# A change to a kernel

A Trainium2 kernel in raw Bass. Each change is traced through the code before it is run; then its result is given, and at the end why.

## The inputs

From the reference program:

~~~python
kernel_name = 'mk_vit_tower_d1_tok_img768_r4_17024e'
~~~

The reference program's inputs, by name, type and shape:

~~~text
x: float32 [16, 3, 96, 96]
L0_tok_ln_weight: float32 [3840]
L0_tok_ln_bias: float32 [3840]
L0_tok_proj_weight: float32 [192, 3840]
L0_tok_proj_bias: float32 [192]
L0_attn_w_qkv: float32 [192, 2304]
L0_attn_scale: float32 [12]
L0_attn_w_out: float32 [768, 192]
L0_attn_b_out: float32 [192]
L0_ffn_Ws: float32 [192, 9]
L0_ffn_bs: float32 [9]
L0_ffn_W1: float32 [9, 192, 768]
L0_ffn_b1: float32 [9, 768]
L0_ffn_W2: float32 [9, 768, 192]
L0_ffn_b2: float32 [9, 192]
~~~

## The kernel

This version passes the check below. Parts that the changes do not touch are left out, as marked.

~~~python
import numpy as np
import concourse.bass as bass
from concourse import mybir
from contextlib import ExitStack
B, C, IMG, PATCH, SIDE = 16, 3, 96, 16, 6
N = SIDE * SIDE
TOK = B * N
D = 192
DH = D // 2
XL = 8
PIX = C * PATCH * 2
HALO = 4 * C * PATCH // XL
ROWS = PIX + HALO
SHIFTS = 5
PATCH_DIM = PATCH * PATCH * C * SHIFTS
HEADS, HD = 12, 64
INNER = HEADS * HD
HP = HEADS // 2
KEEP = int(N * 0.75)
assert N - 1 - KEEP == 8
PAIRS = B // 2
PT = 2 * N
EXP, FF = 9, 768
FM = FF // 128
P = 128
TT = (TOK + P - 1) // P
GS = 64
GROUPS = (TOK + (EXP - 1) * (GS - 1)) // GS
TILES = (GROUPS + 1) // 2
SLOTS = TILES * P
STEPS = (TOK + GS - 1) // GS
# ... lines 32 to 37 stand in the diff
CONST = {}
_at = 0
for _n, _w in (("ident", P), ("upper", P), ("diag", N), ("diag_out", N), ("tri", 64), ("iota", EXP),
               ("steps", 8 * STEPS), ("group", 2 * TILES), ("spare", TT), ("token", TT), ("count", XL)):
    CONST[_n] = (_at, _at + _w)
    _at += _w
CONST_W = _at
def constants():
# ... lines 46 to 60 left out
    cnt = np.ones((C, PATCH, PATCH))
# ... lines 62 to 68 left out
def build(nc, xk, pk, ph, lnw, lnb, pb, wqkv, scale, wout, bout, ws, bs, w1, b1, w2, b2, b1c, consts, out):
# ... lines 70 to 77 left out
    with ExitStack() as ctx:
        def sb(name, shape, dt=fp32):
            return ctx.enter_context(nc.sbuf_tensor(name, shape, dt))
        def sem(name):
            return ctx.enter_context(nc.semaphore(name))
        A_W = 2 * EXP * FF + EXP * FM * D
# ... lines 84 to 92 left out
        pw = take(SHIFTS * XL * D, "p (f s d) -> p f s d", f=SHIFTS, s=XL)
        weff = take(XL * D, "p (s d) -> p s d", s=XL)
        sq = take(XL * TOK, "p (s n) -> p s n", s=XL)
        xsum = take(TOK, "p (a n) -> p a n", a=1)
        sqsum = take(TOK, "p (a n) -> p a n", a=1)
        assert at <= A_W, (at, A_W)
        w1a = region[:, 0:EXP * FF].rearrange("p (e f) -> p e f", e=EXP)
        w1b = region[:, EXP * FF:2 * EXP * FF].rearrange("p (e f) -> p e f", e=EXP)
        w2s = region[:, 2 * EXP * FF:A_W].rearrange("p (e m d) -> p e m d", e=EXP, m=FM)
        cst = sb("cst", [P, CONST_W])
        def const(n, p0=0, p1=P):
            return cst[p0:p1, CONST[n][0]:CONST[n][1]]
        ones = sb("ones", [P, P])
# ... lines 106 to 112 stand in the diff
        ws_s = sb("ws_s", [DH, 2, EXP])
        b2_s = sb("b2_s", [EXP, D])
        b1_s = sb("b1_s", [P, FM])
        scq = sb("scq", [P, HP])
        bias = sb("bias", [P, D])
# ... lines 118 to 126 left out
        xnT = hnT
        qT = sb("qT", [P, HP, TOK + 64])[:, :, :]
        kT = sb("kT", [P, HP, TOK])
        oT = kT
        hcT = oT[:, :, :]
        work = sb("work", [P, 6912])
# ... lines 133 to 145 left out
        se = take2(N, "p (h n) -> p h n", h=1)
        rowm = take2(HEADS, "p (h n) -> p h n", h=HEADS)
        sums = take2(HEADS, "p (h n) -> p h n", h=HEADS)
        inv = take2(HEADS, "p (h n) -> p h n", h=HEADS)
        pblk = [sb(f"pblk{i}", [P, HEADS, P]) for i in range(2)]
# ... lines 151 to 156 stand in the diff
        xT = [take2(2 * P, "p (k n) -> p k n", k=2) for _ in range(2)]
        hs = [take2(FF, "p (m n) -> p m n", m=FM) for _ in range(2)]
        hT = [take2(FF, "p (m n) -> p m n", m=FM) for _ in range(2)]
        ys = [take2(D, "p (a d) -> p a d", a=1) for _ in range(2)]
        ag = [take2(D, "p (a d) -> p a d", a=1) for _ in range(2)]
        acc = take2(TT * D, "p (t d) -> p t d", t=TT)
        cT = take2(TT * P, "p (t n) -> p t n", t=TT)
        wb1 = [wq_all[:, i * 2 * FF:(i + 1) * 2 * FF].rearrange("p (k f) -> p k f", k=2) for i in range(2)]
        qflat = qT.rearrange("p m n -> p (m n)")
        wb2 = [qflat[:, i * FM * D:(i + 1) * FM * D].rearrange("p (m d) -> p m d", m=FM) for i in range(2)]
        lg = sb("lg", [P, TT, EXP])
# ... lines 168 to 177 left out
        ome = sb("ome", [P, TT, 1])
# ... lines 179 to 198 left out
        ps = ctx.enter_context(nc.psum_tensor("ps", [P, 8, 512], fp32))
        x_in = [sem(f"x_in{i}") for i in range(4)]
        lnw_in, cst_in, ph_in, wq_in, wo_in, small_in = (sem(f"{n}_in") for n in (
            "lnw", "cst", "halo_w", "wqkv", "wout", "small"))
        pw_in = [sem(f"pw_in{f}") for f in range(SHIFTS)]
        w1_in, w2_in, wc_in = sem("w1_in"), sem("w2_in"), sem("common_w_in")
        set_up, pads, zeroed = sem("ones_set"), sem("pads_zeroed"), sem("blocks_zeroed")
# ... lines 206 to 214 stand in the diff
            "qk_mm", "v_mm", "s_mm", "pT_mm", "av_mm"))
        qk_ev, v_ev, d_ev, t_ev, o_ev = (sem(n) for n in (
            "qk_ev", "v_ev", "dots_ev", "pT_ev", "oT_ev"))
        top8, dropped, se_sum, se_done, logit, rmax, shifted, expd, summed, invd, probs = (sem(n) for n in (
            "top8", "dropped", "se_sum", "se_done", "logits_ready", "row_max", "shifted", "exp_done",
            "row_sum", "row_inv", "probs_ready"))
        zeros_out = sem("zero_rows_written")
        om_mm, h2_done, lg_mm, lg_ev, le_exp, route, oh_done, rank_mm, cm_done, cT_mm, cT_ev = (
            sem(n) for n in ("out_mm", "h2_done", "router_mm", "router_ev", "router_exp", "route",
                             "onehot", "rank_mm", "mix_done", "mixT_mm", "mixT_ev"))
        lsub, slots_done, pf_done, texp_done, scattered = (sem(n) for n in (
            "logits_less_max", "slots_done", "earlier_tokens", "tile_expert", "scattered"))
        c1_mm, c1_ev, c2_mm, b2_mm, acc_a, acc_b = (sem(n) for n in (
            "common1_mm", "common1_ev", "common2_mm", "b2_mm", "acc_a", "acc_b"))
        xg_in = [sem(f"xg_in{i}") for i in range(2)]
        xT_mm, xT_ev, f1_mm, f1_ev, f2T_mm, f2T_ev, f2_mm, y_ev = (sem(n) for n in (
            "xT_mm", "xT_ev", "up_mm", "gelu_done", "hT_mm", "hT_ev2", "down_mm", "y_ev"))
# ... lines 232 to 239 stand in the diff
        block = ctx.enter_context(nc.Block())
        @block.sync
        def _(sp):
            sp.dma_start(cst[:, :], consts).then_inc(cst_in, 16)
            for i in range(4):
                sp.dma_start(xs[0:ROWS, 2 * i:2 * i + 2], xk[:, 2 * i:2 * i + 2]).then_inc(x_in[i], 16)
            sp.dma_start(lnw_s[0:ROWS], lnw).then_inc(lnw_in, 16)
            sp.dma_start(lnb_s[0:ROWS], lnb).then_inc(lnw_in, 16)
            for f in range(SHIFTS):
                sp.dma_start(pw[0:PIX, f], pk[:, f]).then_inc(pw_in[f], 16)
# ... lines 250 to 257 stand in the diff
            sp.dma_start(b1_s[:, :], b1c).then_inc(small_in, 16)
            sp.dma_start(wq_s[:, :, :], wqkv).then_inc(wq_in, 16)
            sp.dma_start(wo_s[:, :, :], wout).then_inc(wo_in, 16)
            sp.wait_ge(empty_set, 2)
            for i in range(2):
                sp.dma_start(xg_dram[i * SLOTS // 2:(i + 1) * SLOTS // 2, :]
                             .rearrange("(p a) d -> p (a d)", p=P), empty.rearrange("p a d -> p (a d)"))\
                    .then_inc(zeros_out, 16)
            sp.dma_start(acc_dram[TOK:TOK + 1, :], empty[0:1, 0, 0:D]).then_inc(zeros_out, 16)
            sp.wait_ge(proj_mm, TT)
            sp.dma_start(w1a[0:DH, 0], w1[0:DH, 0]).then_inc(wc_in, 16)
            sp.dma_start(w1b[0:DH, 0], w1[DH:D, 0]).then_inc(wc_in, 16)
            sp.dma_start(w2s[:, 0], w2[:, 0]).then_inc(wc_in, 16)
            sp.dma_start(w1a[0:DH, 1:EXP], w1[0:DH, 1:EXP]).then_inc(w1_in, 16)
            sp.dma_start(w1b[0:DH, 1:EXP], w1[DH:D, 1:EXP]).then_inc(w1_in, 16)
            sp.dma_start(w1b[DH:DH + 1, :], b1).then_inc(w1_in, 16)
            sp.dma_start(w2s[:, 1:EXP], w2[:, 1:EXP]).then_inc(w2_in, 16)
            sp.wait_ge(scattered, 16 * TT)
            def load_tile(s):
                wait(sp, xT_mm, s - 1)
                sp.dma_start(xg[s % 2][:, 0, :], xg_dram[s * P:(s + 1) * P, 0:D]).then_inc(xg_in[s % 2], 16)
# ... lines 279 to 282 left out
            for t in range(TT):
                sp.wait_ge(acc_b, t + 1)
                for to in (acc_dram, out):
                    sp.dma_start(to[t * P:t * P + rows(t), :], acc[0:rows(t), t, :]).then_inc(stored, 16)
            for s in range(2, TILES):
                load_tile(s)
            sp.wait_ge(rows_out, 16 * TILES)
        @block.tensor
        def _(pe):
            pe.wait_ge(set_up, 2)
            pe.wait_ge(xsum_done, XL)
# ... lines 294 to 298 left out
            for f in range(SHIFTS):
                pe.wait_ge(pw_in[f], 16)
                if f == 0:
                    pe.wait_ge(ph_in, 16)
                n = ROWS if f == 0 else PIX
                for s in range(XL):
                    o = 32 * (s % 4)
                    mm = nc.tensor.matmul(ps[o:o + 32, 2, 0:D],
                                          lnb_s[0:n, f * XL + s:f * XL + s + 1].broadcast_to([n, 32]),
# ... lines 308 to 313 stand in the diff
            nc.tensor.matmul(ps[:, 0, 0:D], ones[0:1, :], rowv[0:1, 0:D], start=True, stop=False)
            nc.tensor.matmul(ps[:, 0, 0:D], thirty2[:, :], bias4[:, :], start=False, stop=True)\
# ... lines 316 to 321 stand in the diff
                    mm = nc.tensor.transpose(ps[0:DH, bank, k * P:k * P + rows(t)],
                                             hn[0:rows(t), t, k * DH:(k + 1) * DH],
                                             const("ident", 0, rows(t))[:, 0:rows(t)])
                mm.then_inc(hT_mm, 1)
            for t in range(TT):
                if t == 4:
                    pe.wait_ge(h_done, 1)
                for s in range(XL):
                    mm = nc.tensor.matmul(ps[0:rows(t), PROJ_BANK[t], 0:D],
                                          xc[0:ROWS, s, t * P:t * P + rows(t)], weff[0:ROWS, s, :],
# ... lines 332 to 341 stand in the diff
                        pe.wait_ge(bias_ev, 1)
                    if t == 4:
                        pe.wait_ge(hT_ev, 1)
                    transposes(t - 2, t - 1, (7, 0)[t % 2])
            pe.wait_ge(hT_ev, 2)
            transposes(3, 4, 0)
            pe.wait_ge(wq_in, 16)
            def qk(half_, m):
                for which in range(2):
                    n = (half_ * HP + m) * 2 + which
                    wait(pe, qk_ev, n - 3)
                    for k in range(2):
                        mm = nc.tensor.matmul(ps[:, (2, 3, 0, 1)[n % 4], 0:288],
# ... lines 355 to 357 left out
                    mm.then_inc(qk_mm, 1)
            def probs_T(s):
                pe.wait_ge(probs, 2 * s + 2)
                for c, bank in enumerate((0, 1, 7)):
                    for g in range(4):
                        mm = nc.tensor.transpose(ps[:, bank, g * P:(g + 1) * P],
                                                 pblk[s % 2][:, 4 * c + g, :], const("ident"))
                    mm.then_inc(t_mm, 1)
            def av(s):
                pe.wait_ge(v_ev, s + 1)
                wait(pe, o_ev, s)
                pe.wait_ge(t_ev, 3 * s + 3)
                for m in range(HP):
                    for odd in range(2):
                        mm = nc.tensor.matmul(ps[64 * odd:64 * odd + 64, 6, m * PT:(m + 1) * PT],
                                              vv[s % 2][:, 2 * m + odd, :], pT[:, odd * HP + m, :, :],
                                              start=True, stop=True)
                mm.then_inc(av_mm, 1)
            def values(s):
                wait(pe, v_ev, s)
                for c in range(2):
                    for k in range(2):
                        for b in range(2):
                            c0 = s * PT + b * N
                            mm = nc.tensor.matmul(ps[64 * b:64 * b + 64, 2 + c, 0:384], hnT[:, k, c0:c0 + 64],
                                                  wq_s[:, k, 2 * INNER + c * 384:2 * INNER + (c + 1) * 384],
                                                  start=(k == 0), stop=(k == 1))
                mm.then_inc(v_mm, 1)
            def dots(s):
                wait(pe, d_ev, 2 * s)
                for m in range(HP):
                    for b in range(2):
                        c0 = s * PT + b * N
                        for odd in range(2):
                            o = 64 * odd
                            mm = nc.tensor.matmul(ps[64 * b:64 * b + 64, 4 + odd, m * N:(m + 1) * N],
                                                  qT[o:o + 64, m, c0:c0 + 64], kT[o:o + 64, m, c0:c0 + N],
                                                  start=True, stop=True)
                mm.then_inc(s_mm, 1)
            pe.wait_ge(hT_ev, 3)
            qk(0, 0)
            transposes(4, 5, 7)
# ... lines 400 to 415 stand in the diff
                    dots(s)
# ... lines 417 to 470 stand in the diff
                            (ps[:, 6, 0:TT * 8], ones[:, :], pf[:, 0:TT, :], False, True),
                            (ps[:, 6, TT * 8:TT * 8 + 8], ones[:, :], pf[:, TT, :], True, True)):
                        mm = nc.tensor.matmul(to, table, rhs, start=first, stop=last)
                    mm.then_inc(rank_mm, 1)
            pe.wait_ge(cm_done, 2)
# ... lines 476 to 498 stand in the diff
                wait(pe, xT_ev, s - 1)
                for k in range(2):
                    mm = nc.tensor.transpose(ps[0:DH, (4, 7)[par], k * P:(k + 1) * P],
                                             xg[par][:, 0, k * DH:(k + 1) * DH], const("ident"))
                mm.then_inc(xT_mm, 1)
            def up(s):
# ... lines 505 to 507 left out
                pe.wait_ge(wb1_ready, s + 1)
                wait(pe, f1_ev, s)
                for c in range(2):
                    cols = slice(c * 384, (c + 1) * 384)
                    for k, (n, w) in enumerate(((DH, w1a), (DH + 1, w1b))):
                        nc.tensor.matmul(ps[0:GS, c, 0:384], xT[par][0:n, k, 0:GS],
                                         w[0:n, bass.ds(e, 1), cols], start=(k == 0), stop=(k == 1))
                        mm = nc.tensor.matmul(ps[GS:P, c, 0:384], xT[par][0:n, k, GS:P],
                                              wb1[par][0:n, k, cols], start=(k == 0), stop=(k == 1))
                mm.then_inc(f1_mm, 1)
            def hidden_T(s):
                pe.wait_ge(f1_ev, s + 1)
                wait(pe, f2T_ev, s)
                for m in range(FM):
                    mm = nc.tensor.transpose(ps[:, 2 + m // 3, m % 3 * P:(m % 3 + 1) * P], hs[s % 2][:, m, :],
                                             const("ident"))
                mm.then_inc(f2T_mm, 1)
            def down(s):
# ... lines 526 to 528 left out
                pe.wait_ge(wb2_ready, s + 1)
                wait(pe, y_ev, s - 1)
                for m in range(FM):
                    nc.tensor.matmul(ps[0:GS, 5 + par, 0:D], hT[par][:, m, 0:GS], w2s[:, bass.ds(e, 1), m, :],
                                     start=(m == 0), stop=(m == FM - 1))
# ... lines 534 to 542 stand in the diff
                if s + 2 < TILES:
                    tile_T(s + 2)
                if s >= 1:
                    down(s - 1)
# ... lines 547 to 549 left out
        def _(dve):
            nc.vector.memset(ones[:, :], 1.0).then_inc(set_up, 1)
            nc.vector.memset(half[:, :], -0.5).then_inc(set_up, 1)
            nc.vector.memset(thirty2[:, :], 1 / 32)
# ... lines 554 to 556 left out
            nc.vector.memset(lg[:, :, :], 0.0).then_inc(pads, 1)
            cnt = const("count", 0, ROWS)
            dve.wait_ge(cst_in, 16)
            for s in range(XL):
# ... lines 561 to 565 left out
                else:
                    dve.wait_ge(xsum_done, s)
                    nc.vector.scalar_tensor_tensor(out=xsum[0:ROWS, 0, :], in0=xs[0:ROWS, s, :],
                                                   scalar=cnt[:, s:s + 1], in1=xsum[0:ROWS, 0, :],
                                                   op0=ALU.mult, op1=ALU.add).then_inc(xsum_done, 1)
            for half_ in range(2):
                dve.wait_ge(mean_mm, half_ + 1)
                c0 = half_ * 288
                nc.vector.scalar_tensor_tensor(
                    out=xc[0:ROWS, :, c0:c0 + 288],
                    in0=ps[0:ROWS, half_:half_ + 1, 0:288].broadcast_to([ROWS, XL, 288]),
                    scalar=-1.0 / PATCH_DIM, in1=xs[0:ROWS, :, c0:c0 + 288], op0=ALU.mult, op1=ALU.add)\
                    .then_inc(xc_done, 1)
            dve.wait_ge(first_w, XL)
            for f in range(1, SHIFTS):
# ... lines 581 to 604 stand in the diff
            nc.vector.tensor_scalar(var[:, 0:4, 0], ps[:, 3, 0:4], 1.0 / PATCH_DIM, EPS, ALU.mult, ALU.add)
            nc.vector.tensor_scalar(var[0:64, 4:5, 0], ps[0:64, 3, 4:5], 1.0 / PATCH_DIM, EPS,
                                    ALU.mult, ALU.add).then_inc(var_ev, 1)
            dve.wait_ge(rs_done, 2)
            chain = 0
            def norm(t, which, chain):
                n = rows(t)
# ... lines 612 to 618 left out
            def normed(t, which):
                n = rows(t)
                dve.wait_ge(rl_done, which * TT + t + 1)
                nc.vector.tensor_scalar(hn[0:n, t, 0:D], h[0:n, t, :], mv[0:n, t, 0:1], rl[0:n, t, :],
                                        ALU.subtract, ALU.mult).then_inc(hn_done, 1)
            dve.wait_ge(bias_ev, 1)
            for t in range(TT):
                n = rows(t)
                dve.wait_ge(proj_mm, t + 1)
                nc.vector.scalar_tensor_tensor(out=h[0:n, t, :], in0=ps[0:n, PROJ_BANK[t], 0:D],
                                               scalar=rs[0:n, t, :], in1=bias[0:n, :], op0=ALU.mult,
                                               op1=ALU.add).then_inc(h_done, 1)
                dve.wait_ge(h_done, t + 1)
                chain = norm(t, 0, chain)
# ... lines 633 to 638 stand in the diff
                for odd in range(2):
                    nc.vector.scalar_tensor_tensor(
                        out=dd[:, odd * HP:(odd + 1) * HP, ::-1],
                        in0=ps[:, 4 + odd, 0:HP * N].rearrange("p (m n) -> p m n", m=HP), scalar=-1.0,
                        in1=const("diag").unsqueeze(1).broadcast_to([P, HP, N]), op0=ALU.mult, op1=ALU.add)\
                        .then_inc(d_ev, 1)
                dve.wait_ge(d_ev, 2 * s + 2)
                nc.vector.tensor_reduce(sraw[:, 0, :], dd.rearrange("p h n -> p n h"), axis=AX.X,
                                        op=ALU.add).then_inc(se_sum, 1)
# ... lines 648 to 666 left out
            def row_sums(s, par):
                dve.wait_ge(expd, s + 1)
                nc.vector.tensor_reduce(sums[:, :, 0:1], ee[par], axis=AX.X, op=ALU.add).then_inc(summed, 1)
                dve.wait_ge(summed, s + 1)
                wait(dve, probs, 2 * s)
# ... lines 672 to 678 left out
            drop(0, 0)
            pair(1, 1)
            with dve.Fori(1, PAIRS // 2) as i:
                for par in range(2):
# ... lines 683 to 688 stand in the diff
                nc.vector.tensor_tensor(out=h[0:n, t, :], in0=ps[0:n, 2 + t % 2, 0:D], in1=h[0:n, t, :],
                                        op=ALU.add).then_inc(h2_done, 1)
                dve.wait_ge(h2_done, t + 1)
                chain = norm(t, 1, chain)
# ... lines 693 to 695 left out
            for i in range(2):
                ins = nc.vector.memset(xT[i][DH:DH + 1, 1, :], 1.0)
            ins.then_inc(set_up, 1)
            n_route = 0
            def link(ins):
                nonlocal n_route
                n_route += 1
# ... lines 703 to 711 stand in the diff
            for t in range(TT):
                ins = nc.vector.max(out=mx8[:, t, :], in_=lg[:, t, :])
            link(ins)
            for t in range(TT):
                ins = nc.vector.max_index(out=ix8[:, t, :], in_max=mx8[:, t, :], in_values=lg[:, t, :])
            link(ins)
            link(nc.vector.tensor_copy(ixf[:, :, :], ix8[:, :, 0:1]))
            nc.vector.tensor_tensor(out=oh[:, :, :], in0=ixf[:, :, :].broadcast_to([P, TT, EXP]),
                                    in1=const("iota").unsqueeze(1).broadcast_to([P, TT, EXP]),
# ... lines 721 to 736 left out
            nc.vector.tensor_copy(cmix[:, :, 0:1], ome[:, :, :]).then_inc(cm_done, 1)
# ... lines 738 to 750 left out
            link(nc.vector.tensor_tensor(out=rb[:, :, :],
                                         in0=ps[:, 6, 0:TT * 8].rearrange("p (t e) -> p t e", e=8),
                                         in1=base[:, :, :].broadcast_to([P, TT, 8]), op=ALU.add))
            link(nc.vector.tensor_tensor(out=rb2[:, :, :], in0=rb[:, :, :], in1=oh[:, :, 1:EXP], op=ALU.mult))
            nc.vector.tensor_tensor(out=spare[:, :, 0], in0=oh[:, :, 0], in1=const("spare"), op=ALU.mult)
            link(nc.vector.tensor_reduce(slot[:, :, :], rb2[:, :, :], axis=AX.X, op=ALU.add))
            link(nc.vector.tensor_tensor(out=slot_s[:, :, :], in0=slot[:, :, :], in1=spare[:, :, :], op=ALU.add))
            nc.vector.tensor_copy(hn[:, :, D], pr[:, :, 0]).then_inc(slots_done, 1)
            nc.vector.tensor_copy(hn[:, :, D + 1], const("token")).then_inc(slots_done, 1)
            nc.vector.tensor_copy(idx_s[:, :], slot_s[:, :, 0]).then_inc(slots_done, 1)
            link(nc.vector.tensor_tensor(
                out=tge[:, :, :], in0=const("group", 0, 1).unsqueeze(2).broadcast_to([1, 2 * TILES, 8]),
                in1=cum[0:1, :, :].rearrange("p e o -> p o e").broadcast_to([1, 2 * TILES, 8]), op=ALU.is_ge))
# ... lines 764 to 782 stand in the diff
                for k, (n, w) in enumerate(((DH, w1a), (DH + 1, w1b))):
                    ins = nc.vector.tensor_copy(wb1[s % 2][0:n, k, :], w[0:n, bass.ds(e, 1), :])
                ins.then_inc(wb1_ready, 1)
            def second_down(s):
                e = dve.value_load(texi[0:1, 2 * s + 1:2 * s + 2], min_val=1, max_val=EXP - 1)
                wait(dve, f2_mm, s - 1)
                nc.vector.tensor_copy(wb2[s % 2], w2s[:, bass.ds(e, 1), :, :]).then_inc(wb2_ready, 1)
            def xT_out(s):
                dve.wait_ge(xT_mm, s + 1)
                wait(dve, f1_mm, s - 1)
                nc.vector.tensor_copy(xT[s % 2][0:DH], ps[0:DH, (4, 7)[s % 2], 0:2 * P]
                                      .rearrange("p (k n) -> p k n", k=2)).then_inc(xT_ev, 1)
            def hT_out(s):
                dve.wait_ge(f2T_mm, s + 1)
                wait(dve, f2_mm, s - 1)
                nc.vector.tensor_copy(hT[s % 2].rearrange("p (c m) n -> p c (m n)", c=2), ps[:, 2:4, 0:384])\
                    .then_inc(f2T_ev, 1)
            def y_out(s):
# ... lines 801 to 803 left out
                wait(dve, rows_out, 16 * (s - 1))
                nc.vector.scalar_tensor_tensor(out=ys[par][:, 0, :], in0=ps[:, 5 + par, 0:D],
                                               scalar=meta[:, s, 0:1], in1=ag[par][:, 0, :], op0=ALU.mult,
                                               op1=ALU.add).then_inc(y_ev, 1)
            dve.wait_ge(texp_done, 1)
            dve.wait_ge(w1_in, 48)
            dve.wait_ge(w2_in, 16)
# ... lines 811 to 820 stand in the diff
                    xT_out(s + 2)
                if s >= 1:
                    y_out(s - 1)
                hT_out(s)
# ... lines 825 to 828 left out
        def _(act):
            act.wait_ge(lnw_in, 32)
            act.wait_ge(pw_in[0], 16)
            act.wait_ge(ph_in, 16)
            for s in range(XL):
                nc.scalar.activation(weff[0:ROWS, s, :], pw[0:ROWS, 0, s, :], ACT.Copy,
                                           scale=lnw_s[0:ROWS, s:s + 1]).then_inc(first_w, 1)
# ... lines 836 to 841 stand in the diff
                nc.scalar.activation(to[:, :, t * P:t * P + n],
                                     ps[0:DH, bank, 0:2 * P].rearrange("p (k n) -> p k n", k=2)[:, :, 0:n],
                                     ACT.Copy).then_inc(hT_ev, 1)
            for t in range(TT):
                hT_out(t, t, (7, 0)[t % 2], hnT)
            act.wait_ge(small_in, 16 * 7)
            for half_ in range(2):
                for m in range(HP):
                    for which in range(2):
                        n = (half_ * HP + m) * 2 + which
                        act.wait_ge(qk_mm, n + 1)
                        nc.scalar.activation((qT, kT)[which][:, m, half_ * 288:half_ * 288 + 288],
                                             ps[:, (2, 3, 0, 1)[n % 4], 0:288], ACT.Copy,
                                             scale=(scq[:, m:m + 1], 1.0)[which]).then_inc(qk_ev, 1)
            def v_out(s, par):
                act.wait_ge(v_mm, s + 1)
                wait(act, av_mm, s - 1)
                nc.scalar.activation(vv[par].rearrange("p (c h) d -> p c (h d)", c=2), ps[:, 2:4, 0:384],
                                     ACT.Copy).then_inc(v_ev, 1)
            def pT_out(s):
                for c, bank in enumerate((0, 1, 7)):
                    act.wait_ge(t_mm, 3 * s + c + 1)
                    if c == 0:
                        wait(act, av_mm, s)
                    nc.scalar.activation(
                        pT[:, 4 * c:4 * c + 4, :, :],
                        ps[:, bank, :].rearrange("p (g b n) -> p g b n", g=4, b=2)[:, :, :, 0:N],
                        ACT.Copy).then_inc(t_ev, 1)
# ... lines 870 to 874 left out
            def exps(s, par):
                act.wait_ge(shifted, s + 1)
                wait(act, probs, 2 * s - 2)
# ... lines 878 to 888 left out
            with act.Fori(2, PAIRS // 2) as i:
                for par in range(2):
                    pair(2 * i + 1 + par, 1 - par)
            exps(PAIRS - 1, 1)
            for s in (PAIRS - 2, PAIRS - 1):
                pT_out(s)
                o_out(s)
            for t in range(TT):
                hT_out(TT + t, t, 4 + t % 2, xnT)
# ... lines 898 to 904 stand in the diff
            for s in range(TILES):
                act.wait_ge(f1_mm, s + 1)
                wait(act, f2T_mm, s - 1)
                nc.scalar.activation(hs[s % 2].rearrange("p (c m) n -> p c (m n)", c=2), ps[:, 0:2, 0:384],
                                     ACT.Gelu).then_inc(f1_ev, 1)
        @block.gpsimd
        def _(pool):
            for i in range(2):
                nc.gpsimd.memset(pblk[i][:, :, :], 0.0).then_inc(zeroed, 1)
            pool.wait_ge(zeroed, 2)
# ... lines 915 to 920 stand in the diff
                                    op=ALU.pow).then_inc(rs_done, 1)
            nc.gpsimd.tensor_tensor(out=rs[0:64, 4, :], in0=var[0:64, 4, :], in1=half[0:64, :],
                                    op=ALU.pow).then_inc(rs_done, 1)
            def rstd(i, t):
                pool.wait_ge(ve_done, i + 1)
                n = rows(t)
# ... lines 927 to 932 left out
            def logits(s, par):
                pool.wait_ge(dropped, s + 1)
                pool.wait_ge(se_done, s + 1)
                wait(pool, probs, 2 * s - 2)
                nc.gpsimd.tensor_tensor(out=rr[par], in0=se.broadcast_to([P, HEADS, N]), in1=rr[par],
                                        op=ALU.subtract).then_inc(logit, 1)
            def normalise(s, par):
                pool.wait_ge(expd, s + 1)
                pool.wait_ge(invd, s + 1)
                pool.wait_ge(logit, min(PAIRS, s + 2) if isinstance(s, int) else s + 2)
                wait(pool, t_mm, 3 * s - 3)
# ... lines 944 to 957 left out
            pool.wait_ge(probs, 2 * PAIRS)
# ... lines 959 to 961 left out
            pool.wait_ge(hn_done, 2 * TT)
# ... lines 963 to 969 left out
            def common_rows(s):
                wait(pool, y_ev, s - 1)
# ... lines 972 to 976 left out
            for s in range(TILES):
                pool.wait_ge(y_ev, s + 1)
                wait(pool, rows_out, 16 * s)
# ... lines 980 to 1043 left out
~~~

## The check

Each version is built for the chip and then run in the instruction-level simulator with its race detector on. The run must end, and the outputs must be finite and agree with the reference within bounds. A version can fail by a data race, a semaphore race, a deadlock, NaN or inf, wrong values, a read of memory that it has not written, or a refusal by the build. The simulator fills memory that was never written with NaN and refuses most reads of bytes that still belong to an earlier tile.

## Change 1, to the kernel above

~~~diff
--- before.py
+++ after.py
@@ -32,6 +32,7 @@
 ROW = D + 2
 BIG = 1e30
 EPS = 1e-5
+POOL_SLOTS = 5
 PROJ_BANK = (4, 5, 6, 1, 4)
 def rows(t):
     return min(P, TOK - t * P)
@@ -106,7 +107,9 @@
         half = sb("half", [P, 1])
         lnw_s = sb("lnw_s", [P, SHIFTS * XL])
         lnb_s = sb("lnb_s", [P, SHIFTS * XL])
-        rowv = sb("rowv", [1, 3 * D + EXP])
+        rowv = sb("rowv", [1, D])
+        bout_s = sb("bout_s", [P, 1, D])
+        bs_s = sb("bs_s", [P, 1, EXP])
         wq_all = sb("wq_s", [P, 6 * INNER])
         wq_s = wq_all[0:DH, :].rearrange("p (k n) -> p k n", k=2)
         wo_s = sb("wo_s", [P, HP, D])
@@ -151,6 +154,7 @@
         assert at <= 5000
         thirty2 = work[:, 5800:5800 + P]
         bias4 = work[:, 6000:6000 + D]
+        scaled = work[:, 6200:6200 + (XL - POOL_SLOTS) * D].rearrange("p (s d) -> p s d", d=D)
         empty = work[:, 5000:5000 + SLOTS // 2 // P * ROW].rearrange("p (a d) -> p a d", d=ROW)
         at = 0
         xg = [take2(D, "p (a d) -> p a d", a=1) for _ in range(2)]
@@ -206,9 +210,9 @@
         xsum_done, sqsum_done = sem("pixel_sums"), sem("square_sums")
         mean_mm, xc_done, sq_done, var_mm, bias_mm, bias_ev = (sem(n) for n in (
             "mean_mm", "centred", "squared", "var_mm", "bias_mm", "bias_ev"))
-        fold, first_w, var_ev, rs_done, proj_mm = (sem(n) for n in (
-            "folded", "fold_first", "var_ev", "rstd_done", "proj_mm"))
-        h_done = sem("h_done")
+        fold, fold_pool, first_w, var_ev, rs_done, proj_mm = (sem(n) for n in (
+            "folded", "folded_pool", "fold_first", "var_ev", "rstd_done", "proj_mm"))
+        h_done, h_out_b = sem("h_done"), sem("h_with_b_out")
         ln_chain, ve_done, rl_done, hn_done, hT_mm, hT_ev = (sem(n) for n in (
             "ln_chain", "ln_var", "ln_rstd", "hn_done", "hnT_mm", "hnT_ev"))
         qk_mm, v_mm, s_mm, t_mm, av_mm = (sem(n) for n in (
@@ -232,8 +236,8 @@
         meta_in, rows_ready, stored, rows_out = (sem(n) for n in (
             "meta_in", "row_numbers", "common_stored", "rows_out"))
         ag_in = [sem(f"common_in{i}") for i in range(2)]
-        empty_set, wb1_ready, wb2_ready, bias4_mm, bias4_ev = (sem(n) for n in (
-            "empty_set", "second_up_weights", "second_down_weights", "bias4_mm", "bias4_ev"))
+        empty_set, wb1_ready, wb2_ready, bias4_mm, bias4_ev, sq4_mm = (sem(n) for n in (
+            "empty_set", "second_up_weights", "second_down_weights", "bias4_mm", "bias4_ev", "squares4_mm"))
         def wait(eng, s, n):
             if not isinstance(n, int) or n > 0:
                 eng.wait_ge(s, n)
@@ -250,8 +254,8 @@
                 if f == 0:
                     sp.dma_start(pw[PIX:ROWS, 0], ph).then_inc(ph_in, 16)
             sp.dma_start(rowv[0:1, 0:D], pb).then_inc(small_in, 16)
-            sp.dma_start(rowv[0:1, D:2 * D], bout).then_inc(small_in, 16)
-            sp.dma_start(rowv[0:1, 3 * D:], bs).then_inc(small_in, 16)
+            sp.dma_start(bout_s[:, 0, :], bout.broadcast_to([P, D])).then_inc(small_in, 16)
+            sp.dma_start(bs_s[:, 0, :], bs.broadcast_to([P, EXP])).then_inc(small_in, 16)
             sp.dma_start(scq[:, :], scale).then_inc(small_in, 16)
             sp.dma_start(ws_s[:, :, :], ws).then_inc(small_in, 16)
             sp.dma_start(b2_s[:, :], b2).then_inc(small_in, 16)
@@ -308,6 +312,15 @@
                                           pw[0:n, f, s, :], start=(f == 0 and s < 4),
                                           stop=(f == SHIFTS - 1 and s >= 4))
             mm.then_inc(bias4_mm, 1)
+            for s in range(XL):
+                pe.wait_ge(sq_done, s + 1)
+                o = 32 * (s % 4)
+                for half_ in range(2):
+                    mm = nc.tensor.matmul(ps[o:o + 32, 6 + half_, 0:288],
+                                          const("count", 0, ROWS)[:, s:s + 1].broadcast_to([ROWS, 32]),
+                                          sq[0:ROWS, s, half_ * 288:half_ * 288 + 288],
+                                          start=(s < 4), stop=(s >= 4))
+            mm.then_inc(sq4_mm, 1)
             pe.wait_ge(small_in, 16 * 7)
             pe.wait_ge(bias4_ev, 1)
             pe.wait_ge(xc_done, 2)
@@ -316,6 +329,7 @@
                 .then_inc(bias_mm, 1)
             pe.wait_ge(xc_done, 2)
             pe.wait_ge(fold, SHIFTS - 1)
+            pe.wait_ge(fold_pool, 2 * (SHIFTS - 1))
             def transposes(t, ready, bank):
                 pe.wait_ge(hn_done, ready)
                 for k in range(2):
@@ -332,10 +346,10 @@
                                           start=(s == 0), stop=(s == XL - 1))
                 mm.then_inc(proj_mm, 1)
                 if t == 0:
-                    pe.wait_ge(sqsum_done, XL)
+                    pe.wait_ge(sqsum_done, 1)
                     for u in range(TT):
-                        mm = nc.tensor.matmul(ps[0:rows(u), 3, u:u + 1], sqsum[0:ROWS, 0, u * P:u * P + rows(u)],
-                                              ones[0:ROWS, 0:1], start=True, stop=True)
+                        mm = nc.tensor.matmul(ps[0:rows(u), 3, u:u + 1], sqsum[:, 0, u * P:u * P + rows(u)],
+                                              thirty2[:, 0:1], start=True, stop=True)
                     mm.then_inc(var_mm, 1)
                 if t >= 2:
                     if t == 2:
@@ -400,16 +414,15 @@
             pe.wait_ge(hT_ev, 4)
             for m in range(1, HP):
                 qk(0, m)
-            pe.wait_ge(qk_ev, 2 * HP)
-            dots(0)
             pe.wait_ge(hT_ev, 5)
             for m in range(HP):
                 qk(1, m)
-                if m == 3:
-                    dots(1)
+                if m in (0, 3):
+                    pe.wait_ge(qk_ev, 2 * HP)
+                    dots(m // 3)
+            values(0)
             pe.wait_ge(qk_ev, 4 * HP)
             dots(2)
-            values(0)
             values(1)
             for s in range(3, PAIRS + 1):
                 if s < PAIRS:
@@ -417,54 +430,60 @@
                 probs_T(s - 3)
                 values(s - 1)
                 av(s - 3)
-            probs_T(PAIRS - 2)
-            av(PAIRS - 2)
             pe.wait_ge(wo_in, 16)
             def out_proj(t):
                 pe.wait_ge(o_ev, min(PAIRS, (t * P + rows(t) + PT - 1) // PT))
                 wait(pe, h2_done, t - 1)
                 bank = 2 + t % 2
                 for m in range(HP):
-                    nc.tensor.matmul(ps[0:rows(t), bank, 0:D], oT[:, m, t * P:t * P + rows(t)],
-                                     wo_s[:, m, :], start=(m == 0), stop=False)
-                nc.tensor.matmul(ps[0:rows(t), bank, 0:D], ones[0:1, 0:rows(t)], rowv[0:1, D:2 * D],
-                                 start=False, stop=True).then_inc(om_mm, 1)
+                    mm = nc.tensor.matmul(ps[0:rows(t), bank, 0:D], oT[:, m, t * P:t * P + rows(t)],
+                                          wo_s[:, m, :], start=(m == 0), stop=(m == HP - 1))
+                mm.then_inc(om_mm, 1)
             def router(t):
                 pe.wait_ge(hT_ev, TT + t + 1)
                 for k in range(2):
-                    nc.tensor.matmul(ps[0:rows(t), 7, t * EXP:(t + 1) * EXP],
+                    mm = nc.tensor.matmul(ps[0:rows(t), 7, t * EXP:(t + 1) * EXP],
                                      xnT[:, k, t * P:t * P + rows(t)], ws_s[:, k, :],
-                                     start=(k == 0), stop=False)
-                nc.tensor.matmul(ps[0:rows(t), 7, t * EXP:(t + 1) * EXP], ones[0:1, 0:rows(t)],
-                                 rowv[0:1, 3 * D:], start=False, stop=True).then_inc(lg_mm, 1)
+                                     start=(k == 0), stop=(k == 1))
+                mm.then_inc(lg_mm, 1)
             pe.wait_ge(v_ev, PAIRS)
             out_proj(0)
+            probs_T(PAIRS - 2)
             out_proj(1)
+            av(PAIRS - 2)
             probs_T(PAIRS - 1)
+            out_proj(2)
             av(PAIRS - 1)
-            out_proj(2)
             transposes(0, TT + 1, 4)
             out_proj(3)
             transposes(1, TT + 2, 5)
             out_proj(4)
-            for t in range(2, TT):
-                pe.wait_ge(hT_ev, TT + t - 1)
-                transposes(t, TT + t + 1, 4 + t % 2)
-            for t in range(TT):
+            def common_up(m, half_):
+                for k, w in enumerate((w1a, w1b)):
+                    mm = nc.tensor.matmul(ps[:, m % 2 * 2 + half_, 0:288], w[0:DH, 0, m * P:(m + 1) * P],
+                                          xnT[:, k, half_ * 288:half_ * 288 + 288],
+                                          start=(k == 0), stop=(k == 1))
+                mm.then_inc(c1_mm, 1)
+            pe.wait_ge(hT_ev, TT + 1)
+            transposes(2, TT + 3, 4)
+            for t in range(3):
                 router(t)
             pe.wait_ge(wc_in, 48)
+            common_up(0, 0)
+            pe.wait_ge(hT_ev, TT + 2)
+            transposes(3, TT + 4, 5)
+            pe.wait_ge(h2_done, TT)
+            common_up(1, 0)
+            pe.wait_ge(hT_ev, TT + 3)
+            transposes(4, TT + 5, 4)
+            router(3)
+            router(4)
             for m in range(FM):
                 if m >= 2:
                     pe.wait_ge(c1_ev, m - 1)
-                else:
-                    pe.wait_ge(hT_ev, 2 * TT)
-                for half_ in range(2):
-                    for k, w in enumerate((w1a, w1b)):
-                        mm = nc.tensor.matmul(ps[:, m % 2 * 2 + half_, 0:288], w[0:DH, 0, m * P:(m + 1) * P],
-                                              xnT[:, k, half_ * 288:half_ * 288 + 288],
-                                              start=(k == 0), stop=(k == 1))
-                mm.then_inc(c1_mm, 1)
-                if m == 3:
+                    common_up(m, 0)
+                common_up(m, 1)
+                if m == 2:
                     pe.wait_ge(pf_done, TT)
                     for to, table, rhs, first, last in (
                             (ps[:, 6, 0:TT * 8], const("upper"), oh[:, :, 1:EXP], True, False),
@@ -476,23 +495,6 @@
             for t in range(TT):
                 mm = nc.tensor.transpose(ps[0:EXP, (7 if t < 4 else 5), t % 4 * P:t % 4 * P + P], cmix[:, t, :], const("ident"))
             mm.then_inc(cT_mm, 1)
-            pe.wait_ge(c1_ev, FM)
-            for t in range(TT):
-                if t >= 2:
-                    pe.wait_ge(acc_a, t - 1)
-                    pe.wait_ge(acc_b, t - 1)
-                for m in range(FM):
-                    mm = nc.tensor.matmul(ps[0:rows(t), t % 2, 0:D], hcT[:, m, t * P:t * P + rows(t)],
-                                          w2s[:, 0, m, :], start=(m == 0), stop=(m == FM - 1))
-                mm.then_inc(c2_mm, 1)
-                if t == 0:
-                    pe.wait_ge(cT_ev, 2)
-                nc.tensor.matmul(ps[0:rows(t), 2 + t % 2, 0:D], cT[0:EXP, t, 0:rows(t)], b2_s[:, :],
-                                 start=True, stop=True).then_inc(b2_mm, 1)
-            pe.wait_ge(texp_done, 1)
-            pe.wait_ge(w1_in, 48)
-            pe.wait_ge(w2_in, 16)
-            pe.wait_ge(acc_b, TT)
             def tile_T(s):
                 par = s % 2
                 pe.wait_ge(xg_in[par], 16 * (s // 2 + 1))
@@ -534,9 +536,27 @@
                     mm = nc.tensor.matmul(ps[GS:P, 5 + par, 0:D], hT[par][:, m, GS:P], wb2[par][:, m, :],
                                           start=(m == 0), stop=(m == FM - 1))
                 mm.then_inc(f2_mm, 1)
-            tile_T(0)
+            pe.wait_ge(c1_ev, FM)
+            for t in range(TT):
+                if t == TT - 1:
+                    tile_T(0)
+                if t >= 2:
+                    pe.wait_ge(acc_a, t - 1)
+                    pe.wait_ge(acc_b, t - 1)
+                for m in range(FM):
+                    mm = nc.tensor.matmul(ps[0:rows(t), 2 + t % 2, 0:D], hcT[:, m, t * P:t * P + rows(t)],
+                                          w2s[:, 0, m, :], start=(m == 0), stop=(m == FM - 1))
+                mm.then_inc(c2_mm, 1)
+                if t == 0:
+                    pe.wait_ge(cT_ev, 2)
+                nc.tensor.matmul(ps[0:rows(t), 5 + t % 2, 0:D], cT[0:EXP, t, 0:rows(t)], b2_s[:, :],
+                                 start=True, stop=True).then_inc(b2_mm, 1)
             tile_T(1)
+            pe.wait_ge(texp_done, 1)
+            pe.wait_ge(w1_in, 48)
+            pe.wait_ge(w2_in, 16)
             up(0)
+            pe.wait_ge(acc_b, TT)
             for s in range(TILES):
                 if s + 1 < TILES:
                     up(s + 1)
@@ -581,24 +601,12 @@
                 dve.wait_ge(pw_in[f], 16)
                 if f > 1:
                     dve.wait_ge(fold, f - 1)
-                for s in range(XL):
+                for s in range(POOL_SLOTS):
                     c = f * XL + s
                     ins = nc.vector.scalar_tensor_tensor(
                         out=weff[0:PIX, s, :], in0=pw[0:PIX, f, s, :], scalar=lnw_s[0:PIX, c:c + 1],
                         in1=weff[0:PIX, s, :], op0=ALU.mult, op1=ALU.add)
                 ins.then_inc(fold, 1)
-            dve.wait_ge(bias4_mm, 1)
-            nc.vector.tensor_copy(bias4[:, :], ps[:, 2, 0:D]).then_inc(bias4_ev, 1)
-            for s in range(XL):
-                dve.wait_ge(sq_done, s + 1)
-                if s == 0:
-                    nc.vector.tensor_scalar(sqsum[0:ROWS, 0, :], sq[0:ROWS, 0, :], cnt[:, 0:1], None, ALU.mult)\
-                        .then_inc(sqsum_done, 1)
-                else:
-                    dve.wait_ge(sqsum_done, s)
-                    nc.vector.scalar_tensor_tensor(out=sqsum[0:ROWS, 0, :], in0=sq[0:ROWS, s, :],
-                                                   scalar=cnt[:, s:s + 1], in1=sqsum[0:ROWS, 0, :],
-                                                   op0=ALU.mult, op1=ALU.add).then_inc(sqsum_done, 1)
             dve.wait_ge(bias_mm, 1)
             nc.vector.tensor_copy(bias[:, :], ps[:, 0, 0:D]).then_inc(bias_ev, 1)
             dve.wait_ge(var_mm, 1)
@@ -633,6 +641,12 @@
                 if t >= 1:
                     normed(t - 1, 0)
             normed(TT - 1, 0)
+            dve.wait_ge(small_in, 16 * 7)
+            dve.wait_ge(hn_done, TT)
+            nc.vector.tensor_tensor(out=h[:, 0:4, :], in0=h[:, 0:4, :], in1=bout_s.broadcast_to([P, 4, D]),
+                                    op=ALU.add).then_inc(h_out_b, 1)
+            nc.vector.tensor_tensor(out=h[0:64, 4:5, :], in0=h[0:64, 4:5, :], in1=bout_s[0:64],
+                                    op=ALU.add).then_inc(h_out_b, 1)
             def negated_dots(s):
                 dve.wait_ge(s_mm, s + 1)
                 wait(dve, dropped, s)
@@ -683,6 +697,7 @@
                     pair(2 * i + par, par)
             less_max(PAIRS - 1, 1)
             row_sums(PAIRS - 1, 1)
+            dve.wait_ge(h_out_b, 2)
             for t in range(TT):
                 n = rows(t)
                 dve.wait_ge(om_mm, t + 1)
@@ -703,9 +718,11 @@
                 ins.then_inc(route, 1)
                 dve.wait_ge(route, n_route)
             dve.wait_ge(lg_mm, TT)
-            nc.vector.tensor_copy(lg[:, 0:4, :], ps[:, 7, 0:4 * EXP].rearrange("p (t e) -> p t e", e=EXP))
-            link(nc.vector.tensor_copy(lg[0:64, 4:5, :],
-                                       ps[0:64, 7, 4 * EXP:5 * EXP].rearrange("p (t e) -> p t e", e=EXP)))
+            nc.vector.tensor_tensor(out=lg[:, 0:4, :], in0=ps[:, 7, 0:4 * EXP].rearrange("p (t e) -> p t e", e=EXP),
+                                    in1=bs_s.broadcast_to([P, 4, EXP]), op=ALU.add)
+            link(nc.vector.tensor_tensor(out=lg[0:64, 4:5, :],
+                                         in0=ps[0:64, 7, 4 * EXP:5 * EXP].rearrange("p (t e) -> p t e", e=EXP),
+                                         in1=bs_s[0:64], op=ALU.add))
             link(nc.vector.tensor_reduce(lm[:, :, :], lg[:, :, :], axis=AX.X, op=ALU.max))
             nc.vector.tensor_tensor(out=le[:, :, :], in0=lg[:, :, :], in1=lm[:, :, :].broadcast_to([P, TT, EXP]),
                                     op=ALU.subtract).then_inc(lsub, 1)
@@ -764,19 +781,6 @@
             link(nc.vector.tensor_reduce(tex[:, :, :], tge[:, :, :], axis=AX.X, op=ALU.add))
             link(nc.vector.tensor_scalar(tex2[:, :, :], tex[:, :, :], float(EXP - 2), 1.0, ALU.min, ALU.add))
             nc.vector.tensor_copy(texi[:, :], tex2[:, :, 0]).then_inc(texp_done, 1)
-            dve.wait_ge(cT_mm, 1)
-            nc.vector.tensor_copy(cT[0:EXP, 0:4, :], ps[0:EXP, 7, :].rearrange("p (t n) -> p t n", t=4))\
-                .then_inc(cT_ev, 1)
-            nc.vector.tensor_copy(cT[0:EXP, 4, :], ps[0:EXP, 5, 0:P]).then_inc(cT_ev, 1)
-            for t in range(TT):
-                n = rows(t)
-                dve.wait_ge(c2_mm, t + 1)
-                nc.vector.scalar_tensor_tensor(out=acc[0:n, t, :], in0=ps[0:n, t % 2, 0:D], scalar=ome[0:n, t, :],
-                                               in1=h[0:n, t, :], op0=ALU.mult, op1=ALU.add).then_inc(acc_a, 1)
-                dve.wait_ge(b2_mm, t + 1)
-                dve.wait_ge(acc_a, t + 1)
-                nc.vector.tensor_tensor(out=acc[0:n, t, :], in0=ps[0:n, 2 + t % 2, 0:D], in1=acc[0:n, t, :],
-                                        op=ALU.add).then_inc(acc_b, 1)
             def second_up(s):
                 e = dve.value_load(texi[0:1, 2 * s + 1:2 * s + 2], min_val=1, max_val=EXP - 1)
                 wait(dve, f1_mm, s - 1)
@@ -811,10 +815,24 @@
             for s in range(2):
                 second_up(s)
                 second_down(s)
+            dve.wait_ge(cT_mm, 1)
+            nc.vector.tensor_copy(cT[0:EXP, 0:4, :], ps[0:EXP, 7, :].rearrange("p (t n) -> p t n", t=4))\
+                .then_inc(cT_ev, 1)
+            nc.vector.tensor_copy(cT[0:EXP, 4, :], ps[0:EXP, 5, 0:P]).then_inc(cT_ev, 1)
+            for t in range(TT):
+                if t == TT - 1:
+                    xT_out(0)
+                n = rows(t)
+                dve.wait_ge(c2_mm, t + 1)
+                nc.vector.scalar_tensor_tensor(out=acc[0:n, t, :], in0=ps[0:n, 2 + t % 2, 0:D], scalar=ome[0:n, t, :],
+                                               in1=h[0:n, t, :], op0=ALU.mult, op1=ALU.add).then_inc(acc_a, 1)
+                dve.wait_ge(b2_mm, t + 1)
+                dve.wait_ge(acc_a, t + 1)
+                nc.vector.tensor_tensor(out=acc[0:n, t, :], in0=ps[0:n, 5 + t % 2, 0:D], in1=acc[0:n, t, :],
+                                        op=ALU.add).then_inc(acc_b, 1)
+            xT_out(1)
             dve.wait_ge(meta_in, 16)
             nc.vector.tensor_copy(row_i[:, :], meta[:, :, 1]).then_inc(rows_ready, 1)
-            xT_out(0)
-            xT_out(1)
             for s in range(TILES):
                 if s + 2 < TILES:
                     second_up(s + 2)
@@ -836,6 +854,11 @@
             act.wait_ge(xc_done, 2)
             for s in range(XL):
                 nc.scalar.activation(sq[0:ROWS, s, :], xc[0:ROWS, s, :], ACT.Square).then_inc(sq_done, 1)
+            act.wait_ge(bias4_mm, 1)
+            nc.scalar.activation(bias4[:, :], ps[:, 2, 0:D], ACT.Copy).then_inc(bias4_ev, 1)
+            act.wait_ge(sq4_mm, 1)
+            nc.scalar.activation(sqsum.rearrange("p o (a n) -> p (o a) n", a=2), ps[:, 6:8, 0:288], ACT.Copy)\
+                .then_inc(sqsum_done, 1)
             def hT_out(i, t, bank, to):
                 act.wait_ge(hT_mm, i + 1)
                 n = rows(t)
@@ -898,7 +921,7 @@
             act.wait_ge(lsub, 1)
             nc.scalar.activation(le[:, :, :], le[:, :, :], ACT.Exp).then_inc(le_exp, 1)
             for m in range(FM):
-                act.wait_ge(c1_mm, m + 1)
+                act.wait_ge(c1_mm, 2 * m + 2 if m else 3)
                 nc.scalar.activation(hcT[:, m, :].rearrange("p (a n) -> p a n", a=2),
                                      ps[:, m % 2 * 2:m % 2 * 2 + 2, 0:288], ACT.Gelu,
                                      bias=b1_s[:, m:m + 1]).then_inc(c1_ev, 1)
@@ -915,6 +938,17 @@
             nc.gpsimd.memset(empty[:, :, :], 0.0).then_inc(empty_set, 1)
             pool.wait_ge(empty_set, 1)
             nc.gpsimd.memset(empty[:, :, D + 1:ROW], float(TOK)).then_inc(empty_set, 1)
+            pool.wait_ge(first_w, XL)
+            for f in range(1, SHIFTS):
+                pool.wait_ge(pw_in[f], 16)
+                wait(pool, fold_pool, 2 * f - 2)
+                c = slice(f * XL + POOL_SLOTS, (f + 1) * XL)
+                nc.gpsimd.tensor_tensor(out=scaled[0:PIX], in0=pw[0:PIX, f, POOL_SLOTS:, :],
+                                        in1=lnw_s[0:PIX, c].unsqueeze(2).broadcast_to([PIX, XL - POOL_SLOTS, D]),
+                                        op=ALU.mult).then_inc(fold_pool, 1)
+                pool.wait_ge(fold_pool, 2 * f - 1)
+                nc.gpsimd.tensor_tensor(out=weff[0:PIX, POOL_SLOTS:, :], in0=scaled[0:PIX],
+                                        in1=weff[0:PIX, POOL_SLOTS:, :], op=ALU.add).then_inc(fold_pool, 1)
             pool.wait_ge(set_up, 2)
             pool.wait_ge(var_ev, 1)
             nc.gpsimd.tensor_tensor(out=rs[:, 0:4, 0], in0=var[:, 0:4, 0], in1=half[:, :].broadcast_to([P, 4]),
~~~

### Trace

1. Hunks in order.
- Constant `POOL_SLOTS = 5`.
- `rowv` shrinks to [1, D]; `bout_s` and `bs_s` are added, and `scaled` at work columns 6200 on.
- Semaphores `fold_pool`, `h_out_b` and `sq4_mm` are added.
- SP: two broadcast loads replace two row loads.
- PE: square sums in banks 6 and 7; `fold_pool` wait; var matmul over 128 partitions.
- PE: `dots(0)` moves among the `qk` calls, and `values(0)` moves ahead of `pe.wait_ge(qk_ev, 4 * HP)` and `dots(2)`.
- PE: the tail of attention, `out_proj`, `router`, `common_up`, the common expert's second half and `tile_T` are reordered; banks of `c2`/`b2` change.
- DVE: fold limited to 5 slots, bias4 and square sums removed, bias adds on h and lg, cT/acc block moved after `second_down`.
- ACT: bias4 and sqsum copies; new `c1_mm` thresholds.
- Pool: folds slots 5 to 7.

2. Space and operands. `rowv` was 585 fp32 (2340 B) and is 768 B; `bout_s` adds 768 B and `bs_s` 36 B, so the total shrinks. `scaled` covers 6200 to 6776, below 6912; `bias4` ends at 6192, `thirty2` at 5928, `empty` at 5000 + 4·194 = 5776. No overlap while they live. `cT` (5696 to 6336) covers part of `scaled`, but DVE writes it after `cT_mm`, which follows PE's `pe.wait_ge(fold_pool, 2 * (SHIFTS - 1))`.

3. `small_in`: pb, bout, bs, scq, ws, b2, b1 make seven loads, matching `16 * 7`. The broadcast is on the source side, which the Trainium skill's DMA page permits ("A source may repeat").

4. Square sums. For s = 0 the output is partitions 0 to 31 of banks 6 and 7 with start; s = 4 adds there and stops. Each quadrant holds 32 equal rows, so the product with `thirty2[:, 0:1]` = 1/32 over 128 partitions gives the total over eight slots. Is `thirty2` ordered now that `bias4_ev` comes from ACT? PE still waits `xc_done` 2, incremented by DVE after the memset. ACT copies banks 6 and 7 to `sqsum`; PE waits `sqsum_done` 1 after projection t = 0, before bank 6 (t = 2) or bank 7 is written again.

5. Does the early chain cycle? ACT squares need `xc_done`, which needs `mean_mm`; PE's `sq_done` wait needs only those squares; ACT then waits `bias4_mm` and `sq4_mm`, both issued before PE's `bias4_ev` wait. It runs through.

6. Pool fold. f = 1: no wait, increment to 1, wait 1, increment to 2. f = 2: wait 2, then 3 and 4. f = 4 ends at 8, the value PE awaits. `lnw_s` and ACT's f = 0 writes to weff are covered by `first_w` 8. DVE touches slots 0 to 4 only, Pool 5 to 7.

7. h plus bout: DVE waits `hn_done` TT first, so every normalised read is over, and `h_out_b` 2 is awaited before `out_proj` results are added. Values agree with the removed bias row.

8. The `qk` section. Numbers are n = (half·6 + m)·2 + which, bank `(2, 3, 0, 1)[n % 4]`, guard `wait(pe, qk_ev, n - 3)`. That guard covers exactly the earlier user n − 4 of the same bank. `dots(0)` after m = 0 and `dots(1)` after m = 3 wait `qk_ev` 12 and read columns up to 72 + 36 + 64 = 172, below 288: half 0 only. They write banks 4 and 5, which `qk` does not use. That placement holds.

9. `values(0)` now stands directly after the loop and before `pe.wait_ge(qk_ev, 4 * HP)`. It writes `ps[64 * b:64 * b + 64, 2 + c, 0:384]`, banks 2 and 3. Who last used them? Half 1, m = 4: n = 20 goes to bank 2 and n = 21 to bank 3; m = 5 puts n = 22 in bank 0 and n = 23 in bank 1. What has PE waited for by then? At n = 23, `qk_ev` ≥ 20, which means evacuations n = 0 to 19. Nothing covers n = 20 or 21, which need `qk_ev` 21 and 22.

10. Does something inside `values(0)` close it? `wait(pe, v_ev, s)` with s = 0 emits nothing, since the helper skips n ≤ 0. `dots(1)` at m = 3 is earlier. The operands `hnT` and `wq_s` add no wait. In the version before, `pe.wait_ge(qk_ev, 4 * HP)` preceded `values(0)`; it now follows. ACT reads `ps[:, (2, 3, 0, 1)[n % 4], 0:288]` for n = 20 and 21 with only `qk_mm` before it, and its `v_out` comes later on its own queue. So PE's write with start into columns 0 to 383 of banks 2 and 3 is unordered with ACT's read of columns 0 to 287, on all 128 partitions. The Trainium skill's PSUM page states that a TensorE write and a ScalarE read of one bank and quadrant at once raise a collision. This is a conflict in both bytes and bank.

11. Remaining places. `out_proj` writes banks 2 and 3 after `v_ev` PAIRS; `probs_T` uses 0, 1 and 7. `common_up(0, 0)` uses bank 0, already drained through `t_ev` before the last `av`; `common_up(1, 0)` uses bank 2 after `h2_done` TT. `c1_mm` order is (0,0), (1,0), (0,1), (1,1): ACT awaits 3 for m = 0, 4 for m = 1 and 6 for m = 2, all consistent.

12. Common second half: c2 in banks 2 and 3 follows `c1_ev` FM; b2 in banks 5 and 6 follows `cT_ev` 2, which DVE raises after reading bank 6's ranks. `tile_T(0)` at t = 4 needs only the gathered tile, and DVE's `xT_out(0)` at t = 4 follows it in the same order, so no deadlock shows. `up(0)` takes banks 0 and 1 after `c1_ev`.

13. Weighing: the only fault found is step 9. It lies mid-kernel, is independent of data, and no printed line orders the two accesses. The race detector should report PE's `values(0)` against ACT's evacuation of n = 20 or 21. The remaining doubt is whether the detector judges by ordering or by actual overlap in time, since ACT could happen to drain early.

Verdict before the run: it fails with a data race (chance of passing: 7 in 100).

### Result

The version failed with a data race.

~~~text
PsumBankConflict: PSUM bank conflict (core 0): Activation READ(ps) and the earlier PE WRITE(ps) both use PSUM bank 2, partitions 0-31, and nothing orders them: the earlier instruction is PE instruction #214 and engine Activation is only synchronized with PE instructions through #205.
Prior Instruction I-393 :  PE Matmult out=[dt.float32@ps_set+1024:[[4096, 64], [1, 384]]] in=[dt.float32@wq_s_set+3840:[[4608, 96], [1, 384]], dt.float32@hnT_set+640:[[1280, 96], [1, 64]]] start_tensor_calc=False stop_tensor_calc=True tile_size=(128, 64) tile_position=(0, 0) 
Current Instruction I-2903 : ACT Activation wait:S[qk_mm]>=21 out=[dt.float32@qT_set+2848:[[3840, 128], [1, 288]]] in=[dt.float32@ps_set+1024:[[4096, 128], [1, 288]], 0, dt.float32@scq_set+4:[[6, 128], [1, 1]], 0] func=ActivationFunctionType.Copy  update:S[qk_ev]++1
~~~

## Trying a fix

Step 9 found this fault. Instruction #214 is `values(0)` writing bank 2; the Activation is the n = 20 evacuation, `qk_mm` >= 21. Bank 3 with n = 21 is equally open. A repair must supply `qk_ev` 22, or `4 * HP - 2`, before that call while keeping its early place.

~~~diff
--- before.py
+++ after.py
@@ -421,4 +421,5 @@
                     pe.wait_ge(qk_ev, 2 * HP)
                     dots(m // 3)
+            pe.wait_ge(qk_ev, 4 * HP - 2)
             values(0)
             pe.wait_ge(qk_ev, 4 * HP)
~~~

Count 22 means that the evacuations n = 0 to 21 are complete, so banks 2 and 3 are free; n = 22 and 23 use banks 0 and 1. All 24 `qk_mm` increments precede the wait and ACT needs nothing from `values(0)` for them, so no cycle arises. No semaphore or storage is added. The risk left is a second fault in the reordered tail or common expert; its printed bank guards appear consistent, but some lines are left out. Chance of passing: 88 in 100.

The patched version passed the check.

The run confirms that the one added wait is enough for the whole check; the patched version was not run on a chip. The patch cures the fault with the count that banks 2 and 3 need. It gives up only the overlap of `values(0)` with the evacuations n = 20 and 21, since the guard at n = 23 already waited for n = 0 to 19. Placing the call below `pe.wait_ge(qk_ev, 4 * HP)` would also mend it, but would hold it for n = 22 and 23 too.

## Why change 1 failed

The rule that decides the case is on the Trainium skill's PSUM page and in the message: a TensorE write and a ScalarE read of one bank and quadrant must be ordered. Before the change, `pe.wait_ge(qk_ev, 4 * HP)` ahead of `values(0)` did that. On a chip, overlap raises `PSUM_COLLISION` and corrupts the read, and a write that lands first replaces products that ACT has yet to read.

The trace in hindsight. Step 9 decided it by counting what the last guard of the rotation covers, and step 10 closed the other possible orderings and noted the moved wait. Both hold. Step 13 doubted whether the detector needs overlap in time; the message says that nothing orders the pair, which settles that ordering is what counts. The patched version differs from the failing one by the added wait alone, and its pass shows no second fault behind the first.

To carry over. When a change moves a matmul group ahead of a semaphore wait, list the PSUM banks it writes, find the last user of each, and check that a remaining wait covers that user's evacuation; a rotation guard reaches no further than the last user of the bank it is about to fill, and a helper that skips counts of 0 guards nothing on the first trip.
